# A change to a kernel

A Trainium2 kernel in raw Bass. Each change is traced through the code before it is run; then its result is given, and at the end why.

## The inputs

From the reference program:

~~~python
kernel_name = 'mk_gnn_resnorm_d4_gnn_r8_1d918b'
~~~

The reference program's inputs, by name, type and shape:

~~~text
x: float32 [12500, 64]
src: int32 [200000]
dst: int32 [200000]
edge_attr_32: float32 [200000, 32]
edge_type_16: int32 [200000]
L0_gnn_W1: float32 [64, 256]
L0_gnn_b1: float32 [256]
L0_gnn_W2: float32 [256, 64]
L0_gnn_b2: float32 [64]
L1_gnn_mW1: float32 [160, 128]
L1_gnn_mb1: float32 [128]
L1_gnn_mW2: float32 [128, 64]
L1_gnn_mb2: float32 [64]
L1_gnn_uW1: float32 [128, 128]
L1_gnn_ub1: float32 [128]
L1_gnn_uW2: float32 [128, 64]
L1_gnn_ub2: float32 [64]
L2_gnn_Wl1: float32 [64, 128]
L2_gnn_Wr1: float32 [64, 128]
L2_gnn_b1: float32 [128]
L2_gnn_gamma1: float32 [128]
L2_gnn_beta1: float32 [128]
L2_gnn_Wl2: float32 [128, 64]
L2_gnn_Wr2: float32 [128, 64]
L2_gnn_b2: float32 [64]
L3_gnn_weight: float32 [16, 64, 64]
~~~

## The kernel

This version passes the check below. Parts that the changes do not touch are left out, as marked.

~~~python
from contextlib import ExitStack
import concourse.bass as bass
from concourse import mybir
from concourse.alu_op_type import AluOpType as ALU
F32 = mybir.dt.float32
I32 = mybir.dt.int32
I16 = mybir.dt.int16
ACT = mybir.ActivationFunctionType
AX = mybir.AxisListType
N = 12500
E = 200000
D = 64
H = 128
DE = 32
R = 16
P = 128
GROUP = 8
SUPER = GROUP * P
SLOTS = 4
SUPERS = -(-E // (SUPER * SLOTS)) * SLOTS
TURNS = SUPERS // SLOTS
CHUNKS = SUPERS * GROUP
UNIT = 250
HALF = UNIT // 2
UNITS = N // UNIT
WIN = P - DE
NPAD = N + P + 44
LAYERS = 5
LN_EPS = 1e-5
BN_EPS = 1e-5
NORM_FLOOR_SQ = 1e-24
RMAX = bass.bass_isa.ReduceOp.max
SPANS_READY, TABLES_READY, PREP_READY = 6, 43, 45
ROWS_OUT = 4 * 16
CHAIN = [6, 4, 4, 12, 4]
def gnn_kernel(nc, x, xT, src_c, dst_c, dst_r, type_c, efT, W1, b1, W2, b2, mW1, mb1, mW2T, mb2,
               uW1, ub1, uW2, ub2, Wl1, Wr1, sb1, gamma, beta, Wl2, Wr2, sb2, Wrel, out):
    ctx = ExitStack()
    with ctx:
        def sb(name, shape, dt=F32):
            return ctx.enter_context(nc.sbuf_tensor(name, shape, dt))
        def sem(name):
            return ctx.enter_context(nc.semaphore(name))
        def dram(name, shape, dt=F32):
            return nc.dram_tensor(name, shape, dt, kind="Internal").ap()
# ... lines 46 to 48 left out
        h_tab = dram("h_tab", [N, D])
        rel_tab = dram("rel_tab", [N * R, D])
        dst_rows = dram("dst_rows", [1, (SUPERS + 2) * SUPER], I16)
        X = sb("X", [P, 2 * UNITS, D + 1])
        AGG = sb("AGG", [P, NPAD])
        HT = sb("HT", [P, N])
        INV = sb("INV", [P, 2 * UNITS])
        SRC = sb("SRC", [P, CHUNKS + SLOTS * GROUP], I32)
        IDX3 = sb("IDX3", [P, CHUNKS + SLOTS * GROUP], I32)
        DREL = sb("DREL", [P, SUPERS + 1, GROUP])
        FIRST = sb("FIRST", [P, SUPERS + 2])
        FIRSTP = sb("FIRSTP", [P, SUPERS + 2])
        FIRST_I = sb("FIRST_I", [1, SUPERS + 2], I32)
        WINS_I = sb("WINS_I", [1, SUPERS + 2], I32)
        DONE_I = sb("DONE_I", [1, TURNS + 1], I32)
        FRONT_I = sb("FRONT_I", [1, TURNS], I32)
        IDXB = sb("IDXB", [P, SLOTS, GROUP], I32)
        G = sb("G", [P, SLOTS, GROUP, P])
        OH = sb("OH", [P, 2, GROUP, WIN])
        DCUR = sb("DCUR", [P, GROUP])
        FCUR = sb("FCUR", [P, 1])
        TICK = sb("TICK", [1, SLOTS])
        MIXT = HT[:, 0:2 * SUPER].rearrange("p (b e) -> p b e", b=2)
        o = 2 * SUPER
        MIXW = HT[:, o:o + 2 * H].rearrange("p (b n) -> p b n", b=2)
        o += 2 * H
        MOREW = HT[0:WIN, o:o + H]
        o += H
        HID = HT[:, o:o + 2 * SUPER].rearrange("p (b e) -> p b e", b=2)
        o += 2 * SUPER
        DROW = HT[0:WIN, o:o + SUPER].bitcast(I16).rearrange("p (b e) -> p b e", b=2)
        o += SUPER
        DI = HT[:, o:o + CHUNKS].bitcast(I32)
        o += CHUNKS
        DF = HT[:, o:o + CHUNKS]
        o += CHUNKS
        T1 = HT[:, o:o + CHUNKS].bitcast(I32)
        o += CHUNKS
        DST16 = HT[:, o:o + CHUNKS // 2].bitcast(I16)
        FA = sb("FA", [1, 2, SUPERS])
        IOTA = sb("IOTA", [P, P])
        PIOTA = sb("PIOTA", [P, 1])
        IDENT = sb("IDENT", [P, P])
        ONES = sb("ONES", [P, HALF])
        ZERO = sb("ZERO", [P, UNIT])
# ... lines 94 to 97 left out
        b2r, ub2r, sb2r = rows[:, 0:D], rows[:, D:2 * D], rows[:, 2 * D:3 * D]
# ... lines 99 to 112 left out
        wl2 = sb("wl2", [P, D])
        wr2 = sb("wr2", [P, D])
        wrel = sb("wrel", [D, R * D])
        Z = sb("Z", [P, UNIT])
        XU = sb("XU", [P, 2, D + 1])
        IU = sb("IU", [P, 2])
        XT = sb("XT", [D + 1, UNIT])
        POS = sb("POS", [P, 2 * UNIT])
        NEG = sb("NEG", [P, 2 * UNIT])
        HB = POS[:, :].rearrange("p (b n) -> p b n", b=2)
        Y = sb("Y", [P, 2, H])
        Y2 = sb("Y2", [P, 2, H])
        XS = sb("XS", [P, 2, D])
        ST6 = sb("ST6", [P, 2, 6])
        MV = sb("MV", [P, 2, 2])
        SS = sb("SS", [P, 2])
        VE = sb("VE", [P, 2])
        SQ = sb("SQ", [P, 2])
        RS = sb("RS", [P, 2])
        STG = sb("STG", [P, 2, R * D])
        MM = STG[:, 0, 0:2 * SUPERS]
        MR = STG[:, 1, 0:2 * SUPERS]
        BST = sb("BST", [P, UNITS, 6])
        BMV = sb("BMV", [P, 2])
        BT = sb("BT", [P, 4])
        BSC = sb("BSC", [P, 1])
        BSH = sb("BSH", [P, 1])
        def pb(name, shape):
            return ctx.enter_context(nc.psum_tensor(name, shape, F32))
        PH = [pb("PH0", [P, SUPER]), pb("PH1", [P, SUPER])]
        PAG = [pb("PAG0", [P, 512]), pb("PAG1", [P, 512])]
        NA = pb("NA", [P, 512])
        NB = pb("NB", [P, 512])
        PT = NB[:, 256:256 + UNIT]
        x_in = sem("x_in")
        src_in = sem("src_in")
        loaded = sem("loaded")
        agg_zero = sem("agg_zero")
        zero_ready = sem("zero_ready")
        const_pool = sem("const_pool")
        prep = sem("prep")
        spans_out = sem("spans_out")
        rows_out = sem("rows_out")
        products = sem("products")
        idx_staged = [sem(f"idx_staged{h}") for h in range(SLOTS)]
        gathered = [sem(f"gathered{h}") for h in range(SLOTS)]
        released = sem("released")
# ... lines 160 to 162 left out
        pool_go, act_go, dve_go = sem("pool_go"), sem("act_go"), sem("dve_go")
# ... lines 164 to 193 left out
        bn_hot = sem("bn_hot")
        bn_map = sem("bn_map")
        bn_out = sem("bn_out")
        bn_stored = [sem("bn_stored0"), sem("bn_stored1")]
        l3_hot, l3_products, l3_scaled = sem("l3_hot"), sem("l3_products"), sem("l3_scaled")
# ... lines 199 to 210 left out
        ALL_LOADED = 16 * (len(early) + 1)
        block = ctx.enter_context(nc.Block())
        def rows_of(tab, u):
            return tab[bass.ds(u * UNIT, UNIT), :].rearrange("(a p) c -> p a c", p=HALF)
        def within(at):
            return nc.s_assert_within(at, 0, N)
        def unit_of_turn(eng, i):
            return [eng.value_load(DONE_I[0:1, bass.ds(i + k, 1)], min_val=0, max_val=UNITS) for k in range(2)]
        def stage_of_turn(eng, turn_units, node, h):
            lo, hi = turn_units
            with eng.If(hi > lo):
                node(nc.s_assert_within(lo, 0, UNITS - 1), h)
        def last_units(eng, node):
            lo = eng.value_load(DONE_I[0:1, TURNS:TURNS + 1], min_val=0, max_val=UNITS)
            with eng.Fori(lo, UNITS) as u:
                for h in range(SLOTS):
                    node(nc.s_assert_within(u, 0, UNITS - 1), h)
        STORE = [32, 16, 0, 16, 16]
        def all_stored(p):
            return STORE[p] * (UNITS + 1)
        def slot_gathered(p, i):
            return i * (16 * GROUP) + 16 * GROUP * (TURNS * p + 1)
        @block.sync
        def _(sp):
            sp.dma_start(SRC[:, 0:CHUNKS], src_c).then_inc(src_in, 16)
            sp.dma_start(DI, dst_c).then_inc(x_in, 16)
            sp.dma_start(T1, dst_r).then_inc(x_in, 16)
            for tile, array in early:
                sp.dma_start(tile, array).then_inc(loaded, 16)
            sp.wait_ge(agg_zero, 1)
            sp.dma_start(AGG[0:D, 0:N], xT).then_inc(loaded, 16)
            sp.wait_ge(zero_ready, 1)
            sp.dma_start(near_tab[N:N + P, :], ZERO[:, 0:H]).then_inc(rows_out, 16)
            sp.dma_start(near_tab[N + P:NPAD, :], ZERO[0:NPAD - N - P, 0:H]).then_inc(rows_out, 16)
            sp.wait_ge(prep, 1)
            sp.dma_start(dst_rows[0, 0:SUPERS * SUPER].rearrange("(p c) -> p c", p=P), DST16).then_inc(rows_out, 16)
            sp.dma_start(dst_rows[0, SUPERS * SUPER:].rearrange("(p c) -> p c", p=P),
                         ZERO[:, 0:GROUP].bitcast(I16)).then_inc(rows_out, 16)
            def stream(s, b):
                w0 = sp.value_load(FIRST_I[0:1, bass.ds(s, 1)], min_val=0, max_val=N)
                sp.dma_start(MIXT[WIN:P, b, :], efT[:, bass.ds(s * SUPER, SUPER)]).then_inc(ef_in[b], 16)
                sp.dma_start(DROW[:, b, :], dst_rows[:, bass.ds(s * SUPER, SUPER)].to_broadcast([WIN, SUPER]))\
                  .then_inc(ef_in[b], 16)
                sp.dma_start(MIXW[0:WIN, b, :], near_tab[bass.ds(w0, WIN), :]).then_inc(ef_in[b], 16)
                n = sp.value_load(WINS_I[0:1, bass.ds(s, 1)], min_val=1, max_val=P + 4)
                with sp.If(n > 1):
                    with sp.Fori(1, n) as it:
                        sp.reg_add(more, more, 1)
                        sp.wait_ge(more_done, sp.snap(more))
                        sp.dma_start(MOREW, near_tab[bass.ds(within(w0 + it * WIN), WIN), :])\
                          .then_inc(more_in, 16)
                    sp.wait_ge(more_done, sp.snap(sp.snap(more) + 1))
                    sp.sem_inc(sp_go, 1)
            more = sp.alloc_register("sp_more")
            sp.reg_mov(more, 0)
            for p in range(LAYERS):
                numbers = IDX3 if p == 4 else SRC
                if p == 0:
                    sp.wait_ge(const_pool, 4)
                    sp.wait_ge(src_in, 16)
                if p == 4:
                    sp.wait_ge(prep, TABLES_READY)
                for h in range(SLOTS):
                    if p:
                        sp.wait_ge(gathered[h], 16 * GROUP * TURNS * p)
                        sp.wait_ge(idx_staged[h], 16 * (TURNS + 1) * p)
                    sp.dma_start(IDXB[:, h, :], numbers[:, h * GROUP:(h + 1) * GROUP]).then_inc(idx_staged[h], 16)
                if p == 1:
                    sp.wait_ge(rows_out, ROWS_OUT)
                    sp.wait_ge(prep, TABLES_READY)
                    sp.wait_ge(stored[0], all_stored(0))
                    stream(0, 0)
# ... lines 283 to 291 left out
                            sp.sem_inc(sp_go, 1)
                            stream(i * SLOTS + (h + 2), h % 2)
                if p == 2:
                    with sp.Fori(0, UNITS // 2) as i:
                        for b in range(2):
                            sp.wait_ge(bn_out, i * 2 + (b + 3))
                            sp.dma_start(rows_of(h_tab, i * 2 + b),
                                         STG[0:HALF, b, 0:2 * D].rearrange("p (a c) -> p a c", a=2))\
                              .then_inc(bn_stored[b], 16)
            for h in range(SLOTS):
                sp.wait_ge(idx_staged[h], 16 * (TURNS + 1) * LAYERS)
            sp.wait_ge(stored[4], all_stored(4))
        @block.gpsimd
        def _(pool):
            nc.gpsimd.iota(IOTA[:, :], [[1, P]], base=0, channel_multiplier=0,
                           allow_small_or_imprecise_dtypes=True).then_inc(const_pool, 1)
            nc.gpsimd.iota(PIOTA[:, :], [[0, 1]], base=0, channel_multiplier=1,
                           allow_small_or_imprecise_dtypes=True).then_inc(const_pool, 1)
            nc.gpsimd.memset(SRC[:, CHUNKS:], 0).then_inc(const_pool, 1)
            nc.gpsimd.memset(IDX3[:, CHUNKS:], 0).then_inc(const_pool, 1)
            pool.wait_ge(prep, SPANS_READY)
            nc.gpsimd.partition_all_reduce(MR, MM, P, RMAX).then_inc(spans_out, 1)
            tabs = [x, far_tab, x2_tab, h_tab, rel_tab]
            for p in range(LAYERS):
                if p == 0:
                    pool.wait_ge(const_pool, 4)
                if p == 1:
                    pool.wait_ge(stored[0], all_stored(0))
                if p == 2:
                    pool.wait_ge(stored[1], all_stored(1))
                if p == 3:
                    for b in range(2):
                        pool.wait_ge(bn_stored[b], 16 * (UNITS // 2))
                if p == 4:
                    pool.wait_ge(stored[3], all_stored(3))
                w = tabs[p].shape[1]
                with pool.Fori(0, TURNS) as i:
                    for h in range(SLOTS):
                        pool.wait_ge(idx_staged[h], i * 16 + 16 * ((TURNS + 1) * p + 1))
                        pool.wait_ge(released, i * SLOTS + (SUPERS * p + h + 1))
                        pool.sem_inc(pool_go, 1)
                        for j in range(GROUP):
                            pool.indirect_dma_start(
                                out=G[:, h, j, 0:w], out_offset=None, in_=tabs[p],
                                in_offset=bass.IndirectOffsetOnAxis(ap=IDXB[:, h, j:j + 1], axis=0),
                            ).then_inc(gathered[h], 16)
        @block.scalar
        def _(act):
            def root(p, u, n=1, k=0):
                act.wait_ge(var_ready[p], u * n + (k + 1))
                nc.scalar.activation(SQ[0:HALF, :], VE[0:HALF, :], ACT.Sqrt).then_inc(root_ready[p], 1)
            def flip_copy(p, u):
                m = D + 1 if p == 1 else D
                act.wait_ge(flipped[p], u + 1)
                nc.scalar.activation(XT[0:m, :], PT[0:m, :], ACT.Copy).then_inc(flip_copied[p], 1)
            def tile_free(p, u):
                act.wait_ge(stored[p], u * STORE[p] + STORE[p])
                act.sem_inc(act_go, 1)
# ... lines 350 to 379 left out
            def node2(u, stage):
# ... lines 381 to 389 left out
                if stage == 3:
                    act.wait_ge(l2_flipped, u + 1)
                    act.sem_inc(act_go, 1)
                    nc.scalar.activation(HT[:, bass.ds(u * UNIT, UNIT)], NA[:, 0:UNIT], ACT.Copy).then_inc(l2_kept, 1)
            def normalized_hidden(u, b, ready):
                nc.scalar.activation(HB[:, b, :], HT[:, bass.ds(u * UNIT, UNIT)], ACT.Relu,
                                     bias=BSH[:, 0:1], scale=BSC[:, 0:1]).then_inc(ready, 1)
            def batch_norm_table():
                act.wait_ge(bn_var, 1)
                nc.scalar.activation(BT[:, 1:2], BT[:, 0:1], ACT.Sqrt).then_inc(bn_root, 1)
                act.wait_ge(bn_ready, 1)
                act.wait_ge(l2_kept, UNITS)
                act.sem_inc(act_go, 1)
                with act.Fori(0, UNITS // 2) as i:
                    for b in range(2):
                        act.wait_ge(bn_map, i * 2 + (b + 1))
                        act.sem_inc(act_go, 1)
                        normalized_hidden(i * 2 + b, b, bn_hot)
            def node3(u, stage):
                if stage == 0:
                    normalized_hidden(u, 0, l3_hot)
                if stage == 1:
                    act.wait_ge(l3_products, u + 1)
                    for a in range(2):
                        last = nc.scalar.activation(Y2[0:HALF, a, 0:D], NB[0:HALF, a * D:(a + 1) * D], ACT.Copy,
                                                    scale=IU[0:HALF, a:a + 1])
                    last.then_inc(l3_scaled, 1)
                if stage == 2:
                    for k in range(3):
                        root(3, u, 3, k)
                if stage == 3:
                    flip_copy(3, u)
                    tile_free(3, u)
                    for k in range(4):
                        act.wait_ge(l3_map, u * 4 + (k + 1))
                        nc.scalar.activation(STG[0:HALF, k // 2, (k % 2) * 512:(k % 2) * 512 + 512],
                                             (NA, NB)[k % 2][0:HALF, :], ACT.Copy).then_inc(l3_map_copied, 1)
                    act.wait_ge(l3_map_copied, u * 4 + 4)
                    act.dma_start(rows_of(rel_tab.rearrange("(n r) d -> n (r d)", r=R), u), STG[0:HALF, :, :])\
                       .then_inc(stored[3], 16)
            def node4(u, stage):
                if stage == 2:
                    root(4, u)
                if stage == 3:
                    act.wait_ge(x_new[4], u + 1)
                    act.dma_start(rows_of(out, u), XS[0:HALF, :, :]).then_inc(stored[4], 16)
            node = [node0, node1, node2, node3, node4]
            for p in range(LAYERS):
                if STORE[p]:
                    act.sem_inc(stored[p], STORE[p])
            act.wait_ge(loaded, ALL_LOADED)
            act.wait_ge(prep, TABLES_READY)
            act.sem_inc(act_go, 1)
            for p in range(LAYERS):
                if p == 2:
                    act.wait_ge(ef_in[1], 48 * (SUPERS // 2 + 1))
                if p == 3:
                    act.wait_ge(bn_map, UNITS + 2)
                with act.Fori(0, TURNS) as i:
                    turn_units = unit_of_turn(act, i)
                    for h in range(SLOTS):
                        if p == 1:
                            act.wait_ge(mixed, i * SLOTS + (h + 2))
                            nc.scalar.activation(HID[:, h % 2, :], HID[:, h % 2, :], ACT.Relu).then_inc(relu_done, 1)
                        stage_of_turn(act, turn_units, node[p], h)
                last_units(act, node[p])
# ... lines 456 to 458 left out
        def _(dve):
            step = [0]
            def link(ins):
                step[0] += 1
                ins.then_inc(prep, 1)
                dve.wait_ge(prep, step[0])
            nc.vector.memset(ZERO[:, :], 0.0).then_inc(zero_ready, 1)
            nc.vector.memset(AGG[:, :], 0.0).then_inc(agg_zero, 1)
            nc.vector.memset(ONES[:, :], 1.0)
            nc.vector.memset(rows[:, 3 * D:3 * D + H], 0.0)
            nc.vector.memset(G[:, :, :, D:P], 1.0).then_inc(released, 1)
            dve.sem_inc(released, SLOTS - 1)
            dve.wait_ge(x_in, 32)
            link(nc.vector.tensor_copy(DST16, T1))
            link(nc.vector.tensor_copy(DF, DI))
            DFv = DF.rearrange("p (s j) -> p s j", j=GROUP)
# ... lines 475 to 478 left out
            assert step[0] == SPANS_READY
            dve.wait_ge(spans_out, 1)
            link(nc.vector.memset(WINS_I[:, SUPERS:], 1))
            link(nc.vector.tensor_scalar_mul(FIRST[:, 0:SUPERS], MR[:, SUPERS:], -1.0))
            dve.wait_ge(const_pool, 2)
            link(nc.vector.tensor_scalar(FIRSTP[:, :], FIRST[:, :], PIOTA[:, 0:1], None, ALU.add))
            link(nc.vector.tensor_copy(FIRST_I[:, :], FIRST[0:1, :]))
            link(nc.vector.tensor_tensor(DREL[:, 0:SUPERS, :], DFv,
# ... lines 487 to 504 left out
            link(nc.vector.tensor_scalar(FA[:, 1 - a, 0:TURNS], FA[:, a, 0:TURNS], -(UNIT - 1) / 2, 1.0 / UNIT,
                                         ALU.add, ALU.mult))
            link(nc.vector.tensor_scalar_max(FA[:, a, 0:TURNS], FA[:, 1 - a, 0:TURNS], 0.0))
            link(nc.vector.tensor_copy(FRONT_I[:, 0:TURNS], FA[:, a, 0:TURNS]))
            link(nc.vector.memset(FRONT_I[:, 0:1], 0))
            turn_no = IOTA[0:1, 0:TURNS]
            room = 64
            here = slice(room, room + TURNS)
            link(nc.vector.memset(FA[:, :, :], float(N)))
            link(nc.vector.tensor_tensor(FA[:, 0, here], FRONT_I[:, :], turn_no, ALU.subtract))
            a = 0
            for k in (1, 2, 4, 8, 16, 32):
                link(nc.vector.tensor_tensor(FA[:, 1 - a, here], FA[:, a, here],
                                             FA[:, a, room - k:room - k + TURNS], ALU.min))
                a = 1 - a
            link(nc.vector.tensor_tensor(DONE_I[:, 1:], FA[:, a, here], turn_no, ALU.add))
            link(nc.vector.memset(DONE_I[:, 0:1], 0))
            dve.wait_ge(src_in, 16)
            dve.wait_ge(loaded, ALL_LOADED)
            link(nc.vector.tensor_scalar(DI, SRC[:, 0:CHUNKS], float(R), None, ALU.mult))
# ... lines 525 to 527 left out
            dve.wait_ge(products, 1)
            link(nc.vector.tensor_copy(mu[:, :], NA[:, 0:H]))
            link(nc.vector.tensor_copy(u1[D:D + 1, :], NB[0:1, 0:H]))
            dve.sem_inc(mixed, 1)
            dve.sem_inc(added, 2)
            assert step[0] == PREP_READY, step[0]
            far = dve.alloc_register("dve_far")
# ... lines 535 to 538 left out
            def far_link(ins):
                ins.then_inc(far_step, 1)
                dve.reg_add(steps, steps, 1)
                dve.wait_ge(far_step, dve.snap(steps))
                dve.sem_inc(dve_go, 1)
            def one_hot(b, d):
                return nc.vector.tensor_tensor(OH[:, b, :, :], IOTA[:, 0:WIN].unsqueeze(1).to_broadcast([P, GROUP, WIN]),
                                               d.unsqueeze(2).to_broadcast([P, GROUP, WIN]), ALU.is_equal)
            def targets(s):
                return DREL[:, bass.ds(s, 1), :].rearrange("p a j -> p (a j)")
            def add_window(b, m, at):
                dst = AGG[0:m, bass.ds(at, WIN)]
                return nc.vector.tensor_tensor(dst, dst, PAG[b][0:m, 0:WIN], ALU.add)
# ... lines 552 to 569 left out
            def release(h):
                nc.vector.memset(TICK[:, h:h + 1], 0.0).then_inc(released, 1)
            def hot_T(t, b, uses, first=False):
                dve.wait_ge(ef_in[b], uses * 48)
                if not first:
                    dve.wait_ge(pre_done, t)
                dve.sem_inc(dve_go, 1)
                nc.vector.tensor_scalar(MIXT[0:WIN, b, :], DROW[:, b, :], FIRSTP[0:WIN, bass.ds(t, 1)], None,
                                        ALU.is_equal).then_inc(hotT_ready, 1)
            def more_hot_T(t, b):
                n = dve.value_load(WINS_I[0:1, bass.ds(t, 1)], min_val=1, max_val=P + 4)
                with dve.If(n > 1):
                    dve.wait_ge(pre_done, t + 2)
                    far_link(nc.vector.tensor_scalar(FCUR[:, :], FIRSTP[:, bass.ds(t, 1)], 0.0, None, ALU.add))
                    with dve.Fori(1, n) as it:
                        far_link(nc.vector.tensor_scalar(FCUR[:, :], FCUR[:, :], float(WIN), None, ALU.add))
                        dve.reg_add(more, more, 1)
                        dve.wait_ge(more_done, dve.snap(more))
                        nc.vector.tensor_scalar(MIXT[0:WIN, b, :], DROW[:, b, :], FCUR[0:WIN, 0:1], None,
                                                ALU.is_equal).then_inc(more_hot, 1)
                    dve.wait_ge(more_done, dve.snap(dve.snap(more) + 1))
                    dve.sem_inc(dve_go, 1)
            def move(dst, src_):
                return nc.vector.tensor_scalar(dst, src_, 1.0, None, ALU.mult)
            def steps_of(p, u, before=0):
                count = [before]
                def run(*instructions):
                    count[0] += 1
                    instructions[-1].then_inc(chain[p], 1)
                    dve.wait_ge(chain[p], u * CHAIN[p] + count[0])
                def done():
                    assert count[0] == CHAIN[p], (p, count[0])
                return run, done
            def fetch(p, u, m):
                move(Z[0:m, :], AGG[0:m, bass.ds(u * UNIT, UNIT)])
                if p in (2, 3):
                    move(IU[0:HALF, :], INV[0:HALF, bass.ds(u * 2, 2)])
                last = move(XU[0:HALF, :, :] if p else XU[0:HALF, :, 0:D],
                            X[0:HALF, bass.ds(u * 2, 2), :] if p else X[0:HALF, bass.ds(u * 2, 2), 0:D])
                last.then_inc(staged[p], 1)
                dve.wait_ge(staged[p], u + 1)
                nc.vector.tensor_scalar(AGG[:, bass.ds(u * UNIT, UNIT)], ZERO[:, :], 0.0, None, ALU.add)\
                  .then_inc(cleared[p], 1)
# ... lines 613 to 630 left out
            def inverse_norm(p, u, run, w, n, k):
                y = Y[0:HALF, :, 0:w]
                run(nc.vector.tensor_tensor(Y2[0:HALF, :, 0:w], y, y, ALU.mult))
                run(nc.vector.tensor_reduce(SS[0:HALF, :], Y2[0:HALF, :, 0:w], AX.X, ALU.add))
                nc.vector.tensor_scalar(VE[0:HALF, :], SS[0:HALF, :], NORM_FLOOR_SQ, None, ALU.max)\
                  .then_inc(var_ready[p], 1)
                dve.wait_ge(root_ready[p], u * n + (k + 1))
                run(nc.vector.reciprocal(RS[0:HALF, :], SQ[0:HALF, :]))
            def halves(t, w=D):
                return t.rearrange("p (a c) -> p a c", c=w)
# ... lines 641 to 667 left out
            def node1(u, stage):
                if stage == 0:
                    fetch(1, u, H)
                if stage == 3:
                    run, done = steps_of(1, u)
                    dve.wait_ge(y_ready[1], u + 1)
                    run(nc.vector.tensor_tensor(Y[0:HALF, :, 0:D], halves(NB[0:HALF, 0:2 * D]), XU[0:HALF, :, 0:D],
                                                ALU.add))
                    layer_norm(1, u, run)
                    done()
# ... lines 678 to 696 left out
            def batch_norm_table():
                dve.wait_ge(l2_stats, UNITS)
                nc.vector.bn_aggr(BMV[:, :], BST[:, :, :].rearrange("p u c -> p (u c)")).then_inc(bn_step, 1)
                dve.wait_ge(bn_step, 1)
                nc.vector.tensor_scalar(BT[:, 0:1], BMV[:, 1:2], BN_EPS, None, ALU.add).then_inc(bn_var, 1)
                dve.wait_ge(bn_root, 1)
                nc.vector.reciprocal(BT[:, 2:3], BT[:, 1:2]).then_inc(bn_step, 1)
                dve.wait_ge(bn_step, 2)
                nc.vector.tensor_tensor(BSC[:, :], BT[:, 2:3], gam[:, :], ALU.mult).then_inc(bn_step, 1)
                dve.wait_ge(bn_step, 3)
                nc.vector.tensor_tensor(BT[:, 3:4], BMV[:, 0:1], BSC[:, :], ALU.mult).then_inc(bn_step, 1)
                dve.wait_ge(bn_step, 4)
                nc.vector.tensor_tensor(BSH[:, :], bet[:, :], BT[:, 3:4], ALU.subtract).then_inc(bn_ready, 1)
                def rows_out_of_psum(u, b, first):
                    dve.wait_ge(bn_map, u + 3)
                    if not first:
                        dve.wait_ge(bn_stored[b], (u - b) * 8)
                    move(STG[0:HALF, b, 0:2 * D], (NA, NB)[b][0:HALF, 0:2 * D]).then_inc(bn_out, 1)
                for b in range(2):
                    rows_out_of_psum(b, b, True)
                with dve.Fori(1, UNITS // 2) as i:
                    for b in range(2):
                        rows_out_of_psum(i * 2 + b, b, False)
            def node3(u, stage):
                if stage == 0:
                    fetch(3, u, D)
                if stage == 1:
                    run, done = steps_of(3, u)
                    dve.wait_ge(l3_scaled, u + 1)
                    run(nc.vector.tensor_tensor(Y[0:HALF, :, 0:D], halves(NA[0:HALF, 0:2 * D]), Y2[0:HALF, :, 0:D],
                                                ALU.add))
                    dve.sem_inc(dve_go, 1)
                if stage == 2:
                    run, done = steps_of(3, u, 1)
                    for k in range(2):
                        inverse_norm(3, u, run, D, 3, k)
                        run(*[nc.vector.scalar_tensor_tensor(Y[0:HALF, a_, 0:D], Y[0:HALF, a_, 0:D],
                                                             RS[0:HALF, a_:a_ + 1], XU[0:HALF, a_, 0:D],
                                                             ALU.mult, ALU.add) for a_ in range(2)])
                    layer_norm(3, u, run, 3, 2)
                    done()
            def node4(u, stage):
                if stage == 0:
                    fetch(4, u, D)
                if stage == 2:
                    run, done = steps_of(4, u)
                    dve.wait_ge(y_ready[4], u + 1)
                    run(nc.vector.tensor_tensor(Y[0:HALF, :, 0:D], halves(NB[0:HALF, 0:2 * D]), XU[0:HALF, :, 0:D],
                                                ALU.add))
                    layer_norm(4, u, run)
                    done()
            node = [node0, node1, node2, node3, node4]
            one_hot(0, targets(0)).then_inc(onehot_ready, 1)
            for p in range(LAYERS):
# ... lines 751 to 757 left out
                    hot_T(0, 0, 1, first=True)
                    more_hot_T(0, 0)
                with dve.Fori(0, TURNS) as i:
                    turn_units = unit_of_turn(dve, i)
                    for h in range(SLOTS):
                        if p == 1:
                            hot_T(i * SLOTS + (h + 1), (h + 1) % 2, i * (SLOTS // 2) + ((h + 1) // 2 + 1))
                            dve.wait_ge(pre_done, i * SLOTS + (h + 2))
                            dve.wait_ge(gathered[h], slot_gathered(p, i))
                            nc.vector.tensor_tensor(HID[:, h % 2, :], PH[h % 2][:, :],
                                                    G[:, h, :, :].rearrange("p j c -> p (j c)"), ALU.add)\
# ... lines 769 to 788 left out
        def _(pe):
            def mm(dst, lhsT, rhs, start=True, stop=True):
                return nc.tensor.matmul(dst, lhsT, rhs, start=start, stop=stop, skip_group_check=True)
            def with_bias(dst, lhsT, rhs, bias):
                mm(dst, lhsT, rhs, stop=False)
                return mm(dst, ONES[0:1, 0:HALF], bias, start=False)
            def half(a):
                return slice(a * HALF, (a + 1) * HALF)
# ... lines 797 to 809 left out
            def sum_window(p, h, m):
                msg = HID[:, h % 2, :].rearrange("p (j c) -> p j c", j=GROUP) if p == 1 else G[:, h, :, :]
                for j in range(GROUP):
                    last = mm(PAG[h % 2][0:m, 0:WIN], msg[:, j, 0:m], OH[:, h % 2, j, :], j == 0, j == GROUP - 1)
                return last
# ... lines 815 to 827 left out
            def pre(t, b, uses, first=False):
                n = pe.value_load(WINS_I[0:1, bass.ds(t, 1)], min_val=1, max_val=P + 4)
                pe.wait_ge(ef_in[b], uses * 48)
                pe.wait_ge(hotT_ready, t + 1)
                if not first:
                    pe.wait_ge(mixed, t)
                pe.sem_inc(pe_go, 1)
                for j in range(GROUP):
                    c = slice(j * P, (j + 1) * P)
                    last = mm(PH[b][:, c], MIXT[:, b, c], MIXW[:, b, :], j % 4 == 0, j % 4 == 3)
                last.then_inc(pre_done, 1)
                with pe.If(n > 1):
                    with pe.Fori(1, n) as it:
                        pe.reg_add(more, more, 1)
                        window = pe.snap(more)
                        landed = pe.snap(window * 16)
                        pe.wait_ge(more_in, landed)
                        pe.wait_ge(more_hot, window)
                        for j in range(GROUP):
                            c = slice(j * P, (j + 1) * P)
                            last = mm(PH[b][:, c], MIXT[0:WIN, b, c], MOREW, False, j % 4 == 3)
                        last.then_inc(more_done, 1)
            def flip(p, tile, m):
                for a in range(2):
                    last = mm(PT[0:m, half(a)], tile[0:HALF, a, 0:m], IDENT[0:HALF, 0:HALF])
                last.then_inc(flipped[p], 1)
# ... lines 854 to 903 left out
                        last = mm(NA[:, half(a)], Y2[0:HALF, a, :], IDENT[0:HALF, 0:HALF])
                    last.then_inc(l2_flipped, 1)
            def batch_norm_table():
                with pe.Fori(0, UNITS // 2) as i:
                    for b in range(2):
                        pe.wait_ge(bn_hot, i * 2 + (b + 1))
                        pe.wait_ge(bn_out, i * 2 + (b + 1))
                        for a in range(2):
                            last = mm((NA, NB)[b][0:HALF, a * D:(a + 1) * D], HB[:, b, half(a)], wl2[:, :])
                        last.then_inc(bn_map, 1)
            def node3(u, stage):
                if stage == 1:
                    pe.wait_ge(staged[3], u + 1)
                    pe.wait_ge(l3_hot, u + 1)
                    for a in range(2):
                        mm(NB[0:HALF, a * D:(a + 1) * D], Z[0:D, half(a)], IDENT[0:D, 0:D])
                        last = with_bias(NA[0:HALF, a * D:(a + 1) * D], HB[:, 0, half(a)], wr2[:, :], sb2r)
                    last.then_inc(l3_products, 1)
                if stage == 3:
                    pe.wait_ge(x_new[3], u + 1)
                    flip(3, XS, D)
                    pe.wait_ge(flip_copied[3], u + 1)
                    for k in range(4):
                        if k >= 2:
                            pe.wait_ge(l3_map_copied, u * 4 + (k - 1))
                        mm((NA, NB)[k % 2][0:HALF, :], XT[0:D, half(k // 2)],
                           wrel[:, (k % 2) * 512:(k % 2) * 512 + 512]).then_inc(l3_map, 1)
            def node4(u, stage):
                if stage == 1:
                    pe.wait_ge(staged[4], u + 1)
                    for a in range(2):
                        last = mm(NB[0:HALF, a * D:(a + 1) * D], Z[0:D, half(a)], IDENT[0:D, 0:D])
                    last.then_inc(y_ready[4], 1)
            node = [node0, node1, node2, node3, node4]
            for p in range(LAYERS):
                m = (D + 1, H, D, D, D)[p]
                if p == 1:
                    pre(0, 0, 1, first=True)
                with pe.Fori(0, TURNS) as i:
                    turn_units = unit_of_turn(pe, i)
                    for h in range(SLOTS):
                        n = pe.value_load(WINS_I[0:1, bass.ds(i * SLOTS + h, 1)], min_val=1, max_val=P + 4)
                        if p == 1:
# ... lines 947 to 952 left out
def kernel(x, src, dst, edge_attr_32, edge_type_16, L0_gnn_W1, L0_gnn_b1, L0_gnn_W2, L0_gnn_b2,
# ... lines 954 to 959 left out
    def padded(a, last, fill):
        a = np.asarray(a)
        out = np.full(a.shape[:-1] + (last,), fill, a.dtype)
        out[..., :a.shape[-1]] = a
        return out
    def by_chunk(a, fill):
        return padded(a, CHUNKS * P, fill).reshape(CHUNKS, P).T
    def column(a):
        return np.asarray(a).reshape(-1, 1)
    def row(a):
        return np.asarray(a).reshape(1, -1)
# ... lines 971 to 983 left out
    args = [nc.dram_tensor(f"in_{name}", a.shape, mybir.dt.from_np(a.dtype), kind="ExternalInput").ap()
            for name, a in arrays.items()]
    out = nc.dram_tensor("out", (N, D), F32, kind="ExternalOutput").ap()
# ... lines 987 to 990 left out
~~~

## The check

Each version is built for the chip and then run in the instruction-level simulator with its race detector on. The run must end, and the outputs must be finite and agree with the reference within bounds. A version can fail by a data race, a semaphore race, a deadlock, NaN or inf, wrong values, a read of memory that it has not written, or a refusal by the build. The simulator fills memory that was never written with NaN and refuses most reads of bytes that still belong to an earlier tile. The race detector takes semaphore waits and drains, with what follows from them, as order. Queue order serves between TensorE's matmuls and transposes, except in the row-tile case below; on another engine it does not order a compute instruction's write after an earlier compute instruction's read, whatever the distance. It also counts as data races, when nothing orders them, two engines on one PSUM bank and 32-partition quadrant, reads included; two matmuls from different row tiles of one tiling mode into one bank and quadrant; and two Pool instructions in which different Q7 cores both read or both write the same 16 partitions, the cores being counted from each operand's start partition. A wait on an engine's compute instruction covers its earlier compute instructions. Most reads of SBUF or PSUM bytes last written under another tensor's name are refused, padding included.

## Change 1, to the kernel above

~~~diff
--- before.py
+++ after.py
@@ -25,12 +25,14 @@
 UNITS = N // UNIT
 WIN = P - DE
 NPAD = N + P + 44
+BN_UNITS = 5
+BN_STEPS = UNITS // BN_UNITS
 LAYERS = 5
 LN_EPS = 1e-5
 BN_EPS = 1e-5
 NORM_FLOOR_SQ = 1e-24
 RMAX = bass.bass_isa.ReduceOp.max
-SPANS_READY, TABLES_READY, PREP_READY = 6, 43, 45
+SPANS_READY, TABLES_READY, PREP_READY = 6, 33, 35
 ROWS_OUT = 4 * 16
 CHAIN = [6, 4, 4, 12, 4]
 def gnn_kernel(nc, x, xT, src_c, dst_c, dst_r, type_c, efT, W1, b1, W2, b2, mW1, mb1, mW2T, mb2,
@@ -61,7 +63,6 @@
         FIRST_I = sb("FIRST_I", [1, SUPERS + 2], I32)
         WINS_I = sb("WINS_I", [1, SUPERS + 2], I32)
         DONE_I = sb("DONE_I", [1, TURNS + 1], I32)
-        FRONT_I = sb("FRONT_I", [1, TURNS], I32)
         IDXB = sb("IDXB", [P, SLOTS, GROUP], I32)
         G = sb("G", [P, SLOTS, GROUP, P])
         OH = sb("OH", [P, 2, GROUP, WIN])
@@ -85,6 +86,8 @@
         T1 = HT[:, o:o + CHUNKS].bitcast(I32)
         o += CHUNKS
         DST16 = HT[:, o:o + CHUNKS // 2].bitcast(I16)
+        HBN = G[:, :, :, :].rearrange("p h j c -> p (h j c)")[:, 0:2 * BN_UNITS * UNIT]\
+            .rearrange("p (b n) -> p b n", b=2)
         FA = sb("FA", [1, 2, SUPERS])
         IOTA = sb("IOTA", [P, P])
         PIOTA = sb("PIOTA", [P, 1])
@@ -119,7 +122,7 @@
         XT = sb("XT", [D + 1, UNIT])
         POS = sb("POS", [P, 2 * UNIT])
         NEG = sb("NEG", [P, 2 * UNIT])
-        HB = POS[:, :].rearrange("p (b n) -> p b n", b=2)
+        HB = POS[:, 0:UNIT]
         Y = sb("Y", [P, 2, H])
         Y2 = sb("Y2", [P, 2, H])
         XS = sb("XS", [P, 2, D])
@@ -214,17 +217,23 @@
             return tab[bass.ds(u * UNIT, UNIT), :].rearrange("(a p) c -> p a c", p=HALF)
         def within(at):
             return nc.s_assert_within(at, 0, N)
-        def unit_of_turn(eng, i):
+        def units_of_turn(eng, i):
             return [eng.value_load(DONE_I[0:1, bass.ds(i + k, 1)], min_val=0, max_val=UNITS) for k in range(2)]
         def stage_of_turn(eng, turn_units, node, h):
             lo, hi = turn_units
             with eng.If(hi > lo):
                 node(nc.s_assert_within(lo, 0, UNITS - 1), h)
+                if h == SLOTS - 1:
+                    second = eng.snap(lo + 1)
+                    with eng.If(hi > second):
+                        units(eng, second, hi, node)
+        def units(eng, lo, hi, node):
+            with eng.Fori(lo, hi) as u:
+                for h in range(SLOTS):
+                    node(nc.s_assert_within(u, 0, UNITS - 1), h)
         def last_units(eng, node):
             lo = eng.value_load(DONE_I[0:1, TURNS:TURNS + 1], min_val=0, max_val=UNITS)
-            with eng.Fori(lo, UNITS) as u:
-                for h in range(SLOTS):
-                    node(nc.s_assert_within(u, 0, UNITS - 1), h)
+            units(eng, lo, UNITS, node)
         STORE = [32, 16, 0, 16, 16]
         def all_stored(p):
             return STORE[p] * (UNITS + 1)
@@ -235,9 +244,12 @@
             sp.dma_start(SRC[:, 0:CHUNKS], src_c).then_inc(src_in, 16)
             sp.dma_start(DI, dst_c).then_inc(x_in, 16)
             sp.dma_start(T1, dst_r).then_inc(x_in, 16)
+            sp.wait_ge(const_pool, 2)
+            sp.wait_ge(src_in, 16)
+            for h in range(SLOTS):
+                sp.dma_start(IDXB[:, h, :], SRC[:, h * GROUP:(h + 1) * GROUP]).then_inc(idx_staged[h], 16)
             for tile, array in early:
                 sp.dma_start(tile, array).then_inc(loaded, 16)
-            sp.wait_ge(agg_zero, 1)
             sp.dma_start(AGG[0:D, 0:N], xT).then_inc(loaded, 16)
             sp.wait_ge(zero_ready, 1)
             sp.dma_start(near_tab[N:N + P, :], ZERO[:, 0:H]).then_inc(rows_out, 16)
@@ -265,15 +277,11 @@
             sp.reg_mov(more, 0)
             for p in range(LAYERS):
                 numbers = IDX3 if p == 4 else SRC
-                if p == 0:
-                    sp.wait_ge(const_pool, 4)
-                    sp.wait_ge(src_in, 16)
                 if p == 4:
                     sp.wait_ge(prep, TABLES_READY)
-                for h in range(SLOTS):
-                    if p:
-                        sp.wait_ge(gathered[h], 16 * GROUP * TURNS * p)
-                        sp.wait_ge(idx_staged[h], 16 * (TURNS + 1) * p)
+                for h in range(SLOTS if p else 0):
+                    sp.wait_ge(gathered[h], 16 * GROUP * TURNS * p)
+                    sp.wait_ge(idx_staged[h], 16 * (TURNS + 1) * p)
                     sp.dma_start(IDXB[:, h, :], numbers[:, h * GROUP:(h + 1) * GROUP]).then_inc(idx_staged[h], 16)
                 if p == 1:
                     sp.wait_ge(rows_out, ROWS_OUT)
@@ -292,49 +300,59 @@
                             sp.sem_inc(sp_go, 1)
                             stream(i * SLOTS + (h + 2), h % 2)
                 if p == 2:
-                    with sp.Fori(0, UNITS // 2) as i:
+                    with sp.Fori(0, BN_STEPS // 2) as i:
                         for b in range(2):
                             sp.wait_ge(bn_out, i * 2 + (b + 3))
-                            sp.dma_start(rows_of(h_tab, i * 2 + b),
-                                         STG[0:HALF, b, 0:2 * D].rearrange("p (a c) -> p a c", a=2))\
+                            sp.dma_start(h_tab[bass.ds((i * 2 + b) * (BN_UNITS * UNIT), BN_UNITS * UNIT), :]
+                                         .rearrange("(a p) c -> p a c", p=HALF),
+                                         STG[0:HALF, b, 0:2 * BN_UNITS * D].rearrange("p (a c) -> p a c", c=D))\
                               .then_inc(bn_stored[b], 16)
             for h in range(SLOTS):
                 sp.wait_ge(idx_staged[h], 16 * (TURNS + 1) * LAYERS)
             sp.wait_ge(stored[4], all_stored(4))
         @block.gpsimd
         def _(pool):
+            nc.gpsimd.memset(SRC[:, CHUNKS:], 0).then_inc(const_pool, 1)
+            nc.gpsimd.memset(IDX3[:, CHUNKS:], 0).then_inc(const_pool, 1)
             nc.gpsimd.iota(IOTA[:, :], [[1, P]], base=0, channel_multiplier=0,
                            allow_small_or_imprecise_dtypes=True).then_inc(const_pool, 1)
             nc.gpsimd.iota(PIOTA[:, :], [[0, 1]], base=0, channel_multiplier=1,
                            allow_small_or_imprecise_dtypes=True).then_inc(const_pool, 1)
-            nc.gpsimd.memset(SRC[:, CHUNKS:], 0).then_inc(const_pool, 1)
-            nc.gpsimd.memset(IDX3[:, CHUNKS:], 0).then_inc(const_pool, 1)
-            pool.wait_ge(prep, SPANS_READY)
-            nc.gpsimd.partition_all_reduce(MR, MM, P, RMAX).then_inc(spans_out, 1)
+            def gathers(p, i, h, chunks=GROUP):
+                pool.wait_ge(idx_staged[h], i * 16 + 16 * ((TURNS + 1) * p + 1))
+                pool.wait_ge(released, i * SLOTS + (SUPERS * p + h + 1))
+                pool.sem_inc(pool_go, 1)
+                for j in range(chunks):
+                    pool.indirect_dma_start(
+                        out=G[:, h, j, 0:tabs[p].shape[1]], out_offset=None, in_=tabs[p],
+                        in_offset=bass.IndirectOffsetOnAxis(ap=IDXB[:, h, j:j + 1], axis=0),
+                    ).then_inc(gathered[h], 16)
+                if chunks < GROUP:
+                    pool.sem_inc(gathered[h], 16 * (GROUP - chunks))
             tabs = [x, far_tab, x2_tab, h_tab, rel_tab]
             for p in range(LAYERS):
-                if p == 0:
-                    pool.wait_ge(const_pool, 4)
                 if p == 1:
                     pool.wait_ge(stored[0], all_stored(0))
                 if p == 2:
                     pool.wait_ge(stored[1], all_stored(1))
                 if p == 3:
                     for b in range(2):
-                        pool.wait_ge(bn_stored[b], 16 * (UNITS // 2))
+                        pool.wait_ge(bn_stored[b], 16 * (BN_STEPS // 2))
                 if p == 4:
                     pool.wait_ge(stored[3], all_stored(3))
-                w = tabs[p].shape[1]
-                with pool.Fori(0, TURNS) as i:
+                start = 0
+                if p == 0:
                     for h in range(SLOTS):
-                        pool.wait_ge(idx_staged[h], i * 16 + 16 * ((TURNS + 1) * p + 1))
-                        pool.wait_ge(released, i * SLOTS + (SUPERS * p + h + 1))
-                        pool.sem_inc(pool_go, 1)
-                        for j in range(GROUP):
-                            pool.indirect_dma_start(
-                                out=G[:, h, j, 0:w], out_offset=None, in_=tabs[p],
-                                in_offset=bass.IndirectOffsetOnAxis(ap=IDXB[:, h, j:j + 1], axis=0),
-                            ).then_inc(gathered[h], 16)
+                        gathers(0, 0, h)
+                        if h == 1:
+                            pool.wait_ge(prep, SPANS_READY)
+                            nc.gpsimd.partition_all_reduce(MR, MM, P, RMAX).then_inc(spans_out, 1)
+                    start = 1
+                with pool.Fori(start, TURNS - 1) as i:
+                    for h in range(SLOTS):
+                        gathers(p, i, h)
+                for h in range(SLOTS):
+                    gathers(p, TURNS - 1, h, min(GROUP, -(-E // P) - ((TURNS - 1) * SLOTS + h) * GROUP))
         @block.scalar
         def _(act):
             def root(p, u, n=1, k=0):
@@ -391,8 +409,8 @@
                     act.wait_ge(l2_flipped, u + 1)
                     act.sem_inc(act_go, 1)
                     nc.scalar.activation(HT[:, bass.ds(u * UNIT, UNIT)], NA[:, 0:UNIT], ACT.Copy).then_inc(l2_kept, 1)
-            def normalized_hidden(u, b, ready):
-                nc.scalar.activation(HB[:, b, :], HT[:, bass.ds(u * UNIT, UNIT)], ACT.Relu,
+            def normalized_hidden(tile, first, ready):
+                nc.scalar.activation(tile, HT[:, bass.ds(first, tile.shape[1])], ACT.Relu,
                                      bias=BSH[:, 0:1], scale=BSC[:, 0:1]).then_inc(ready, 1)
             def batch_norm_table():
                 act.wait_ge(bn_var, 1)
@@ -400,14 +418,14 @@
                 act.wait_ge(bn_ready, 1)
                 act.wait_ge(l2_kept, UNITS)
                 act.sem_inc(act_go, 1)
-                with act.Fori(0, UNITS // 2) as i:
+                with act.Fori(0, BN_STEPS // 2) as i:
                     for b in range(2):
                         act.wait_ge(bn_map, i * 2 + (b + 1))
                         act.sem_inc(act_go, 1)
-                        normalized_hidden(i * 2 + b, b, bn_hot)
+                        normalized_hidden(HBN[:, b, :], (i * 2 + b) * (BN_UNITS * UNIT), bn_hot)
             def node3(u, stage):
                 if stage == 0:
-                    normalized_hidden(u, 0, l3_hot)
+                    normalized_hidden(HB, u * UNIT, l3_hot)
                 if stage == 1:
                     act.wait_ge(l3_products, u + 1)
                     for a in range(2):
@@ -437,16 +455,18 @@
             for p in range(LAYERS):
                 if STORE[p]:
                     act.sem_inc(stored[p], STORE[p])
+            act.wait_ge(zero_ready, 1)
+            nc.scalar.copy(AGG[D:P, 0:N].rearrange("p (u n) -> p u n", n=UNIT),
+                           ZERO[D:P, :].unsqueeze(1).to_broadcast([P - D, UNITS, UNIT])).then_inc(agg_zero, 1)
+            nc.scalar.copy(AGG[:, N:NPAD], ZERO[:, 0:NPAD - N]).then_inc(agg_zero, 1)
             act.wait_ge(loaded, ALL_LOADED)
             act.wait_ge(prep, TABLES_READY)
             act.sem_inc(act_go, 1)
             for p in range(LAYERS):
                 if p == 2:
                     act.wait_ge(ef_in[1], 48 * (SUPERS // 2 + 1))
-                if p == 3:
-                    act.wait_ge(bn_map, UNITS + 2)
                 with act.Fori(0, TURNS) as i:
-                    turn_units = unit_of_turn(act, i)
+                    turn_units = units_of_turn(act, i)
                     for h in range(SLOTS):
                         if p == 1:
                             act.wait_ge(mixed, i * SLOTS + (h + 2))
@@ -462,12 +482,11 @@
                 step[0] += 1
                 ins.then_inc(prep, 1)
                 dve.wait_ge(prep, step[0])
-            nc.vector.memset(ZERO[:, :], 0.0).then_inc(zero_ready, 1)
-            nc.vector.memset(AGG[:, :], 0.0).then_inc(agg_zero, 1)
             nc.vector.memset(ONES[:, :], 1.0)
             nc.vector.memset(rows[:, 3 * D:3 * D + H], 0.0)
-            nc.vector.memset(G[:, :, :, D:P], 1.0).then_inc(released, 1)
+            nc.vector.memset(G[:, :, :, D:D + 1], 1.0).then_inc(released, 1)
             dve.sem_inc(released, SLOTS - 1)
+            nc.vector.memset(ZERO[:, :], 0.0).then_inc(zero_ready, 1)
             dve.wait_ge(x_in, 32)
             link(nc.vector.tensor_copy(DST16, T1))
             link(nc.vector.tensor_copy(DF, DI))
@@ -480,7 +499,7 @@
             dve.wait_ge(spans_out, 1)
             link(nc.vector.memset(WINS_I[:, SUPERS:], 1))
             link(nc.vector.tensor_scalar_mul(FIRST[:, 0:SUPERS], MR[:, SUPERS:], -1.0))
-            dve.wait_ge(const_pool, 2)
+            dve.wait_ge(const_pool, 4)
             link(nc.vector.tensor_scalar(FIRSTP[:, :], FIRST[:, :], PIOTA[:, 0:1], None, ALU.add))
             link(nc.vector.tensor_copy(FIRST_I[:, :], FIRST[0:1, :]))
             link(nc.vector.tensor_tensor(DREL[:, 0:SUPERS, :], DFv,
@@ -505,20 +524,8 @@
             link(nc.vector.tensor_scalar(FA[:, 1 - a, 0:TURNS], FA[:, a, 0:TURNS], -(UNIT - 1) / 2, 1.0 / UNIT,
                                          ALU.add, ALU.mult))
             link(nc.vector.tensor_scalar_max(FA[:, a, 0:TURNS], FA[:, 1 - a, 0:TURNS], 0.0))
-            link(nc.vector.tensor_copy(FRONT_I[:, 0:TURNS], FA[:, a, 0:TURNS]))
-            link(nc.vector.memset(FRONT_I[:, 0:1], 0))
-            turn_no = IOTA[0:1, 0:TURNS]
-            room = 64
-            here = slice(room, room + TURNS)
-            link(nc.vector.memset(FA[:, :, :], float(N)))
-            link(nc.vector.tensor_tensor(FA[:, 0, here], FRONT_I[:, :], turn_no, ALU.subtract))
-            a = 0
-            for k in (1, 2, 4, 8, 16, 32):
-                link(nc.vector.tensor_tensor(FA[:, 1 - a, here], FA[:, a, here],
-                                             FA[:, a, room - k:room - k + TURNS], ALU.min))
-                a = 1 - a
-            link(nc.vector.tensor_tensor(DONE_I[:, 1:], FA[:, a, here], turn_no, ALU.add))
-            link(nc.vector.memset(DONE_I[:, 0:1], 0))
+            link(nc.vector.tensor_copy(DONE_I[:, 1:], FA[:, a, 0:TURNS]))
+            link(nc.vector.memset(DONE_I[:, 0:2], 0))
             dve.wait_ge(src_in, 16)
             dve.wait_ge(loaded, ALL_LOADED)
             link(nc.vector.tensor_scalar(DI, SRC[:, 0:CHUNKS], float(R), None, ALU.mult))
@@ -528,6 +535,7 @@
             dve.wait_ge(products, 1)
             link(nc.vector.tensor_copy(mu[:, :], NA[:, 0:H]))
             link(nc.vector.tensor_copy(u1[D:D + 1, :], NB[0:1, 0:H]))
+            dve.wait_ge(agg_zero, 2)
             dve.sem_inc(mixed, 1)
             dve.sem_inc(added, 2)
             assert step[0] == PREP_READY, step[0]
@@ -707,14 +715,14 @@
                 nc.vector.tensor_tensor(BT[:, 3:4], BMV[:, 0:1], BSC[:, :], ALU.mult).then_inc(bn_step, 1)
                 dve.wait_ge(bn_step, 4)
                 nc.vector.tensor_tensor(BSH[:, :], bet[:, :], BT[:, 3:4], ALU.subtract).then_inc(bn_ready, 1)
-                def rows_out_of_psum(u, b, first):
-                    dve.wait_ge(bn_map, u + 3)
+                def rows_out_of_psum(k, b, first):
+                    dve.wait_ge(bn_map, k + 3)
                     if not first:
-                        dve.wait_ge(bn_stored[b], (u - b) * 8)
-                    move(STG[0:HALF, b, 0:2 * D], (NA, NB)[b][0:HALF, 0:2 * D]).then_inc(bn_out, 1)
+                        dve.wait_ge(bn_stored[b], (k - b) * 8)
+                    move(STG[0:HALF, b, 0:2 * BN_UNITS * D], PH[b][0:HALF, 0:2 * BN_UNITS * D]).then_inc(bn_out, 1)
                 for b in range(2):
                     rows_out_of_psum(b, b, True)
-                with dve.Fori(1, UNITS // 2) as i:
+                with dve.Fori(1, BN_STEPS // 2) as i:
                     for b in range(2):
                         rows_out_of_psum(i * 2 + b, b, False)
             def node3(u, stage):
@@ -758,7 +766,7 @@
                     hot_T(0, 0, 1, first=True)
                     more_hot_T(0, 0)
                 with dve.Fori(0, TURNS) as i:
-                    turn_units = unit_of_turn(dve, i)
+                    turn_units = units_of_turn(dve, i)
                     for h in range(SLOTS):
                         if p == 1:
                             hot_T(i * SLOTS + (h + 1), (h + 1) % 2, i * (SLOTS // 2) + ((h + 1) // 2 + 1))
@@ -904,12 +912,12 @@
                         last = mm(NA[:, half(a)], Y2[0:HALF, a, :], IDENT[0:HALF, 0:HALF])
                     last.then_inc(l2_flipped, 1)
             def batch_norm_table():
-                with pe.Fori(0, UNITS // 2) as i:
+                with pe.Fori(0, BN_STEPS // 2) as i:
                     for b in range(2):
                         pe.wait_ge(bn_hot, i * 2 + (b + 1))
                         pe.wait_ge(bn_out, i * 2 + (b + 1))
-                        for a in range(2):
-                            last = mm((NA, NB)[b][0:HALF, a * D:(a + 1) * D], HB[:, b, half(a)], wl2[:, :])
+                        for a in range(2 * BN_UNITS):
+                            last = mm(PH[b][0:HALF, a * D:(a + 1) * D], HBN[:, b, half(a)], wl2[:, :])
                         last.then_inc(bn_map, 1)
             def node3(u, stage):
                 if stage == 1:
@@ -917,7 +925,7 @@
                     pe.wait_ge(l3_hot, u + 1)
                     for a in range(2):
                         mm(NB[0:HALF, a * D:(a + 1) * D], Z[0:D, half(a)], IDENT[0:D, 0:D])
-                        last = with_bias(NA[0:HALF, a * D:(a + 1) * D], HB[:, 0, half(a)], wr2[:, :], sb2r)
+                        last = with_bias(NA[0:HALF, a * D:(a + 1) * D], HB[:, half(a)], wr2[:, :], sb2r)
                     last.then_inc(l3_products, 1)
                 if stage == 3:
                     pe.wait_ge(x_new[3], u + 1)
@@ -940,7 +948,7 @@
                 if p == 1:
                     pre(0, 0, 1, first=True)
                 with pe.Fori(0, TURNS) as i:
-                    turn_units = unit_of_turn(pe, i)
+                    turn_units = units_of_turn(pe, i)
                     for h in range(SLOTS):
                         n = pe.value_load(WINS_I[0:1, bass.ds(i * SLOTS + h, 1)], min_val=1, max_val=P + 4)
                         if p == 1:
~~~

### Trace

1. Hunks in order.
- Constants: BN_UNITS=5, BN_STEPS=10, prep marks 33/35.
- FRONT_I goes. HBN aliases G, and HB shrinks to POS[:,0:250].
- `units_of_turn`/`units`: several units may run in one turn, under a nested If and Fori.
- SP: IDXB staging moves up behind `const_pool>=2` and `src_in>=16`. The AGG load loses its `agg_zero` wait.
- SP p=2: 10 stores of 1250 rows.
- Pool: SRC/IDX3 memsets come first. Gathers for turn 0 run before and around the all-reduce, and the last turn is peeled with fewer chunks.
- Act: HBN writes in the batch-norm table, AGG zeroing, and the `bn_map` wait at p=3 removed.
- DVE: G memset narrowed to column D, ZERO moved, `const_pool` 4, DONE_I direct, `agg_zero>=2`, PH moves of 640 columns.
- PE: ten products per step into PH[b].

2. Sizes: SUPERS=196, TURNS=49, CHUNKS=1568, UNITS=50. Removed links: FRONT copy, FRONT memset, FA memset, subtract, six min steps, DONE add, DONE memset, which is 12. Two are added. 43-10=33 and 45-10=35, so both asserts hold.

3. HBN bounds. G has 4*8*128=4096 columns and HBN takes 2*1250=2500. `HT[:, bass.ds(first,1250)]` starts at 11250 in step 9 and ends at 12500=N. `half(a)` for a=9 ends at 1250. PH[b] output is 10*64=640 columns: a=0..7 fill bank 0 exactly, a=8,9 lie in bank 1. No matmul crosses a bank. Each is a complete start/stop group, and as the Trainium skill states for PSUM, `first_mm` clears bits and not data, so finished columns survive. STG[.., b, 0:640] fits in 1024. The store views 1250 rows as 10x125 against STG 125x10x64, so the rows match.

4. Batch-norm semaphores. `bn_map, k+3` and `bn_out, i*2+(b+3)` imply two preset units each; the preset lines are left out, but the indices have the same form as before.
- k=0: Act waits `bn_map>=1`, a preset.
- k=2: it waits 3, met after PE's step 0, so HBN[0] is free.
- PE at k=2 waits `bn_out>=3`, met by the move of k=0, so PH[0] is free.
- DVE's move at k=2 waits `bn_stored[0]>=16`.
- k=9: it waits `bn_stored[1]>=64`, four stores. The fifth gives 80=16*5, Pool's wait.
The ring is sound.

5. Does HBN overwrite G while layer 2 still uses it? Act waits `l2_kept>=50`, which its own node2 sets after `l2_flipped>=50`. Unit 49 cannot end before the last turn's sums: the DONE value at TURNS comes from the front of turn 48, at most round((12499-124.5)/250)=49, so `last_units` runs it. PE issues it after all window sums, and the sums waited for the gathers (those waits are partly left out). On the other side, layer 3's gathers wait for both `bn_stored` at 80, which follow bn_out, then bn_map, then PE's HBN reads. The line `pool.wait_ge(bn_stored[b], 16 * (BN_STEPS // 2))` closes it.

6. The removed Act wait `bn_map, UNITS+2`: it kept node3's HB write behind the table's HB reads. The table now reads HBN, another tensor. Act's node3 STG write follows `l3_map`, which follows PE waits on layer-3 gathers, hence all bn_stored. POS was last read by PE in node1, before `l2_flipped` 50, which Act has waited for. Nothing is left open.

7. Multi-unit turns. DONE[i+1]=front(i); entries 0 and 1 are zero. If DONE[i]=3 and DONE[i+1]=6, unit 3 runs over stages 0..3, and after stage 3 `second`=4, so Fori 4..6 runs units 4 and 5. A step of 1 gives `hi > second` false. Coverage is contiguous up to DONE[49], then the tail. All three engines place the loop at the same spot, and waits count by u. Are these units complete? front(i) concerns edges before turn i, the same bound unit 3 used at stage 0, and stage 3 is later. Would a falling front break it? The old form could also go negative on a fall, since its difference is one plus a nonpositive change. The lines forming the front are left out.

8. AGG. Act writes partitions 64..127 columns 0..N and all partitions of N..NPAD (172 columns from a 250-wide ZERO). The DMA writes 0..63 columns 0..N. These are disjoint. Act waits `zero_ready`. DVE waits `agg_zero>=2` and `ALL_LOADED` before its first add; both agg_zero increments are Act's, and both are needed. The broadcast source is a 3-D pattern of 64 partitions from 64, legal on ScalarE. Act waits for DVE's early memset only, so there is no cycle.

9. IDXB staging. It reads SRC[:,0:32] after `src_in`. Restaging for turn 49 reads the pad columns, zeroed under `const_pool>=2`, now SRC and IDX3. DVE reads IOTA/PIOTA after 4, which covers the iotas. Pool's IDXB reads wait `idx_staged>=16`.

10. Last turn: 1563-(192+h)*8 gives 27, 19, 11, 3, so h=3 gathers 3 chunks and adds 80: 48+80=128. Can the 80 meet an earlier wait? Pool first waits `released` at 192+196p+4, so turn 47 of slot 3 has been consumed, and that consumer waited its full count. The final value needs all three DMAs. Chunks 3..7 hold turn 47's finite rows. In layer 1 these are 128 wide and fully written. Their edges are padding, which previously carried row 0's nonzero data, so the result cannot have relied on zeros there.

11. G columns 65..127 are no longer set. Layer 0 reads `0:m` with m=65. Layer 1 gathers all 128. Layers 2..4 read 64. No unwritten read.

12. `released` at start. `memset(G...).then_inc(released,1)` is followed by `dve.sem_inc(released, 3)`. Pool's first wait is `>=1`, formerly behind `prep>=6`, now only behind idx_staged. Can the sequencer's 3 arrive before the memset's 1? The Trainium skill warns that a sequencer increment is not a completion signal. So `>=1` may be met by either. Bytes: the gather writes columns 0:64 and the memset column 64, so no data clash on either path. PE's reads of column 64 come after DVE's later linked work. What remains is whether this counts as a semaphore race. Both increments come from one engine's queue, and the check takes a wait on an engine's instruction as covering its earlier ones. It stays the thinnest point.

13. Pool's all-reduce after h=1 waits `prep>=6`, fed by x_in alone. DVE waits spans_out. Slots 2 and 3 follow. No cycle appears.

14. Weighing: no certain fault was found. The riskiest new access is HBN over G, closed by `l2_kept` on entry and `bn_stored` on exit. The residual risk is a semaphore race on `released` at Pool's first wait, then the left-out node bodies under multi-unit turns. The forecast is a pass.

Verdict before the run: it passes the check (chance of passing: 69 in 100).

### Result

The version failed with a semaphore race.

~~~text
SemaphoreRace: Pool (I-851) waits for semaphore $118 released >= 1, which can be met by DVE (I-3019) (incremented it to 1) and also by DVE (I-3020) (incremented it to 4): on hardware the wait may pass after either.
~~~

## Trying a fix

Step 12 names the pair: I-3019 is the `G` memset that takes `released` to 1, I-3020 the `sem_inc` of 3 that takes it to 4. Without Pool's earlier `prep` wait, nothing orders them before I-851. DVE must wait for the memset before it adds 3.

~~~diff
--- before.py
+++ after.py
@@ -486,4 +486,5 @@
             nc.vector.memset(rows[:, 3 * D:3 * D + H], 0.0)
             nc.vector.memset(G[:, :, :, D:D + 1], 1.0).then_inc(released, 1)
+            dve.wait_ge(released, 1)
             dve.sem_inc(released, SLOTS - 1)
             nc.vector.memset(ZERO[:, :], 0.0).then_inc(zero_ready, 1)
~~~

Only the memset can meet the new DVE wait, and the 3 is ordered after it. Pool's wait for 1 then counts the memset alone, and its waits for 2 to 4 need the 3 as well. The memset waits for nothing, so no cycle arises, and the totals stay the same. The risk left is a second fault behind this one: the early gathers, `HBN` over `G`, or left-out bodies under several units in a turn. Chance of passing: 82 in 100.

The patched version stopped with an error in the simulator.

~~~text
RuntimeError: Attempt to update semaphore #117 gathered3 but it's being used by a software dma
~~~

### A second try, on top of the first

The race on `released` is not reported this time; another fault now shows. It lies in the same change's peeled last turn. `min(GROUP, 1563 - 48 * 32 - 8 * h)` gives 8, 8, 8 and 3 chunks, so only slot 3 falls short. Three indirect DMAs give `gathered[3]` 48, and `pool.sem_inc(gathered[h], 16 * (GROUP - chunks))` tries to add 80. The message refuses that update: semaphore $117, `gathered3`, is in use by software DMAs. Step 10 checked the total of 128, not who may write it. A repair must let DMAs alone raise the count, and `slot_gathered` and SP's `16 * GROUP * TURNS * p` fix it at 128 a turn. Changing those counts would likely reach left-out waits. Gathering all 8 chunks, as before the change, supplies 128. No other printed `sem_inc` targets a semaphore of Pool's DMAs.

~~~diff
--- before.py
+++ after.py
@@ -319,15 +319,13 @@
             nc.gpsimd.iota(PIOTA[:, :], [[0, 1]], base=0, channel_multiplier=1,
                            allow_small_or_imprecise_dtypes=True).then_inc(const_pool, 1)
-            def gathers(p, i, h, chunks=GROUP):
+            def gathers(p, i, h):
                 pool.wait_ge(idx_staged[h], i * 16 + 16 * ((TURNS + 1) * p + 1))
                 pool.wait_ge(released, i * SLOTS + (SUPERS * p + h + 1))
                 pool.sem_inc(pool_go, 1)
-                for j in range(chunks):
+                for j in range(GROUP):
                     pool.indirect_dma_start(
                         out=G[:, h, j, 0:tabs[p].shape[1]], out_offset=None, in_=tabs[p],
                         in_offset=bass.IndirectOffsetOnAxis(ap=IDXB[:, h, j:j + 1], axis=0),
                     ).then_inc(gathered[h], 16)
-                if chunks < GROUP:
-                    pool.sem_inc(gathered[h], 16 * (GROUP - chunks))
             tabs = [x, far_tab, x2_tab, h_tab, rel_tab]
             for p in range(LAYERS):
@@ -349,9 +347,7 @@
                             nc.gpsimd.partition_all_reduce(MR, MM, P, RMAX).then_inc(spans_out, 1)
                     start = 1
-                with pool.Fori(start, TURNS - 1) as i:
+                with pool.Fori(start, TURNS) as i:
                     for h in range(SLOTS):
                         gathers(p, i, h)
-                for h in range(SLOTS):
-                    gathers(p, TURNS - 1, h, min(GROUP, -(-E // P) - ((TURNS - 1) * SLOTS + h) * GROUP))
         @block.scalar
         def _(act):
~~~

Every turn of every slot now raises `gathered` by eight DMAs of 16, 128 in all, and no sequencer instruction touches it. Layer 0 runs turn 0 apart and turns 1 to 48 in the loop, the other layers 0 to 48, so the counts match the old ones. Padding rows are gathered as in the version that passed. The risk lies in parts the failed run may not have reached: the batch-norm steps over `HBN` and the turns with several units. Chance of passing: 77 in 100.

The patched version passed the check.

The pass bears out both causes; the patched version was not run on a chip. The patch cures both faults and gives up the short last turn. "DVE must wait for the memset" is too strong: a wait of Pool for `released >= SLOTS` before its first gather would need both increments, so neither alone could meet it. That changing the counts would reach other waits rests on lines that are left out. No other printed place needs mending.

## Why change 1 failed

For `released` the rule is the message's: a wait that either of two increments can meet, with nothing to fix which lands first, is a semaphore race. Before the change, `pool.wait_ge(prep, SPANS_READY)` stood ahead of every gather, and `prep` reaches 6 only through DVE waits placed after both increments, so the count was already full. The change put the gathers of slots 0 and 1 ahead of that wait.

The second fault has its own rule, also from its message: a semaphore in use by software DMAs takes no `sem_inc`. Before the change, `gathered` rose by the indirect DMAs' `.then_inc(gathered[h], 16)` alone, eight per slot and turn.

On a chip the early pass is likely harmless (not run): layer 0 gathers write columns 0:64, the memset column 64. The skill says SDMA does read-modify-write below 512 B, and these rows are 256 B, so this is not shown to be safe here.

The trace in hindsight. Step 12 found the pair and wrote "So `>=1` may be met by either". It then softened this with "Both increments come from one engine's queue, and the check takes a wait on an engine's instruction as covering its earlier ones". The check says this of a wait on a compute instruction, which `sem_inc` is not, and covering earlier instructions helps only once it is known which increment met the wait. Disjoint bytes answer a data race, not this one; the check lists a semaphore race separately. Step 12 had itself noted that the `prep` wait was gone from the front, yet step 14 kept the race on `released` only as a residual risk.

Step 10 recounted 48+80=128 and asked whether the 80 could meet an earlier wait. It did not ask whether a `sem_inc` may touch a semaphore that software DMAs increment, and the second run refused exactly that. The counts in steps 2, 3, 4 and 10 stand on recount.

To carry over. When a change moves a semaphore wait ahead of another wait that used to stand before it, list every increment that can reach its threshold. An engine-attached increment followed by a `sem_inc` on the same semaphore is a race for any wait that either alone can meet, even if the bytes are disjoint, unless the `sem_inc` is ordered after the first increment or after the wait, or at least one of the two increments is ordered before the wait. When a change makes up a count, check which instructions may write that semaphore as well as the total: one in use by software DMAs takes no `sem_inc`.
